# A change to a kernel

A Trainium2 kernel in raw Bass. Each change is traced through the code before it is run; then its result is given, and at the end why.

## The inputs

From the reference program:

~~~python
kernel_name = 'mk_prb_d1_jaxref_r4_7ad9c8'
~~~

The reference program's inputs, by name, type and shape:

~~~text
L0_attn_x: float32 [4, 1024, 256]
L0_attn_qkv_w: float32 [256, 768]
L0_attn_qkv_b: float32 [768]
L0_attn_rq_w: float32 [256, 64]
L0_attn_rq_b: float32 [64]
L0_attn_rkv_w: float32 [256, 128]
L0_attn_rkv_b: float32 [128]
L0_attn_rout_w: float32 [64, 256]
L0_attn_rout_b: float32 [256]
L0_attn_out_w: float32 [256, 256]
L0_attn_out_b: float32 [256]
L0_attn_gl_w: float32 [16, 1]
L0_attn_gr_w: float32 [16, 1]
L0_ffn_gate_w: float32 [64, 256]
L0_ffn_gate_bias: float32 [64]
L0_ffn_We_gate: float32 [64, 256, 128]
L0_ffn_We_up: float32 [64, 256, 128]
L0_ffn_We_down: float32 [64, 128, 256]
L0_ffn_Ws_gate: float32 [256, 128]
L0_ffn_Ws_up: float32 [256, 128]
L0_ffn_Ws_down: float32 [128, 256]
~~~

## The kernel

This version passes the check below. Parts that the changes do not touch are left out, as marked.

~~~python
from contextlib import ExitStack
import concourse.bass as bass
import concourse.mybir as mybir
from concourse.alu_op_type import AluOpType as ALU
ACT = mybir.ActivationFunctionType
AX_X = mybir.AxisListType.X
F32 = mybir.dt.float32
I32 = mybir.dt.int32
U32 = mybir.dt.uint32
BF16 = mybir.dt.bfloat16
P = 128
B, S, D = 4, 1024, 256
T = B * S
NB = T // P
BPS = S // P
DC = D // P
H, HD = 16, 16
HPC = P // HD
NPAIR = H // 2
LD, LH = 64, 4
LHD = LD // LH
VA = HD + 2
# ... lines 23 to 25 left out
NLAT = 64
CH = S // NLAT
LPB = P // CH
PPC = NPAIR // DC
E, F, K = 64, 128, 8
# ... lines 31 to 41 left out
HALF = NB // 2
# ... lines 43 to 46 left out
ROWS = 4
ROUND = 2.0 ** 23
MANY = 9
ZROWS = 4
# ... lines 51 to 53 left out
SCATTER_HALVES = 30
# ... lines 55 to 58 left out
TINY = 1e-30
def build(nc, A, out):
    with ExitStack() as ctx:
        def sb(name, shape, dt=F32):
            return ctx.enter_context(nc.sbuf_tensor(name, shape, dt))
        def ps(name, shape):
            return ctx.enter_context(nc.psum_tensor(name, shape, F32))
        def sem(name):
            return ctx.enter_context(nc.semaphore(name))
        x_all = sb("x_all", [P, NB, D])
        xT_all = sb("xT_all", [P, NB, DC, P])
        wqk = sb("wqk", [P, DC, 2 * D])
        wv = sb("wv", [P, DC, H, HD + 1])
        wrq = sb("wrq", [P, DC, 2 * LD])
        wrkv = sb("wrkv", [P, DC, 2 * LD])
# ... lines 74 to 83 left out
        brv = sb("brv", [P, LD])
# ... lines 85 to 87 left out
        ident = sb("ident", [P, P])
        own_head = sb("own_head", [P, HPC])
        rk_head = sb("rk_head", [P, LH])
        masks = sb("masks", [P, 2, 2 * WIN])
        lat_wide = sb("lat_wide", [P, NLAT - LPB + NLAT])
# ... lines 93 to 100 left out
        table = lambda n: shared_mem[:, n * NB * E:(n + 1) * NB * E].rearrange("p (t e) -> p t e", t=NB)
        ra_t, rb_t, scores_t, sc_t = (table(n) for n in (0, 1, 3, 4))
# ... lines 103 to 105 left out
        rows_in = shared_mem[:, 0:ROWS * K * D].rearrange("p (j k d) -> p j k d", j=ROWS, k=K)
        gbias = sb("gbias", [P, E])
        before = sb("before", [P, P], BF16)
        ones = sb("ones", [P, P], BF16)
        small = sb("small", [P, 4, NB * G])
        top8 = sb("top8", [P, NB, K])
        slot8 = sb("slot8", [P, NB, K])
# ... lines 113 to 120 stand in the diff
        tail_idx = sb("tail_idx", [P, E // EPD], U32)
        total_row = sb("total_row", [1, 1], I32)
        sel_b = sb("sel_b", [P, NB, E], BF16)
        per_e = sb("per_e", [P, 6, E])
# ... lines 125 to 133 left out
        idx_st = sb("idx_st", [P, ROWS, K], U32)
# ... lines 135 to 137 left out
        kT = sb("kT", [P, DC, 2 * P])
        va = sb("va", [P, 2, H, VA])
        v_mid = sb("v_mid", [P, NPAIR, PV])
        oa = sb("oa", [P, H, VA])
# ... lines 142 to 147 stand in the diff
        sm_mem = sb("sm", [P, 8 * D])
        nmax = sb("nmax", [P, 4, 2])
        pr_mem = sb("pr", [P, 8 * D])
        prT_mem = sb("prT", [P, 8 * P])
# ... lines 152 to 154 left out
        lsm, lneg = (small[:, n, :].rearrange("p (h n) -> p h n", h=LH) for n in range(2))
        local, mixed = (small[:, n, :].rearrange("p (h d) -> p h d", h=H) for n in (2, 3))
        lmax = sb("lmax", [P, LH])
        lpr = sb("lpr", [P, LH, NLAT])
        lprT = sb("lprT", [P, 2, P])
        lden = sb("lden", [P, LH])
        lrec = sb("lrec", [P, LH])
# ... lines 162 to 177 left out
        xs = pr_mem[:, 0:XS * 2 * D].rearrange("p (j a d) -> p j a d", j=XS, a=2)
        ys = sm_mem[:, 0:YS * 2 * D].rearrange("p (j a d) -> p j a d", j=YS, a=2)
        xsT = sm_mem[:, YS * 2 * D:(YS + 2) * 2 * D].rearrange("p (j a c t) -> p j a c t", j=2, a=2, c=DC)
# ... lines 181 to 187 stand in the diff
        tg = sb("tg", [F, P])
        sg = sb("sg", [F, P])
        hs = sb("hs", [F, P])
# ... lines 191 to 195 left out
        psT = ps("psT", [P, 2, 512])
        psM = ps("psM", [P, 512])
        psO = ps("psO", [P, 512])
        turn_banks = (psT[:, 0, :], psT[:, 1, :], psM[:], psO[:])
        rank_banks = (psS[:, 0, :], psS[:, 1, :], psT[:, 0, :], psT[:, 1, :])
# ... lines 201 to 220 left out
        xT_kept = sem("xT_kept")
        xn_out = [sem(f"xn_out{j}") for j in range(XN)]
        x_biased = sem("x_biased")
# ... lines 224 to 231 stand in the diff
        q_staged = sem("q_staged")
        q_kept = sem("q_kept")
        k_shifted = sem("k_shifted")
# ... lines 235 to 250 left out
        lat_kv = sem("lat_kv")
# ... lines 252 to 271 left out
        out_ready = sem("out_ready")
        acc_done = sem("acc_done")
# ... lines 274 to 309 left out
        rows_landed = sem("rows_landed")
        weights_kept = sem("weights_kept")
        combine_steps = sem("combine_steps")
        combined = sem("combined")
        slot_rows = nc.dram_tensor("slot_rows", (SLOTS + E * P, D), F32, kind="Internal").ap()
# ... lines 315 to 325 left out
        def _(sp):
# ... lines 327 to 334 left out
            with nc.allow_non_contiguous_dma("biases, one value a partition"):
# ... lines 336 to 356 left out
                ):
                    sp.dma_start(dst, src).then_inc(w_in, 16)
                sp.wait_ge(wrout_cleared, 1)
                sp.dma_start(wrout[LD:LD + 1, 0:D], A["L0_attn_rout_b"].rearrange("(a d) -> a d", a=1)).then_inc(w_in, 16)
# ... lines 361 to 367 left out
            def stage_scatter(j, i, first):
                if not first:
                    sp.wait_ge(scattered[j], 16 * K * i)
# ... lines 371 to 378 left out
            total = sp.value_load(total_row[0:1, 0:1], min_val=T * K // P, max_val=TILES)
            def clear_unused(n):
                rows_of = slot_rows[bass.ds(total * P + n * (P * ZROWS), P * ZROWS), :]
                sp.dma_start(rows_of.rearrange("(p r) d -> p (r d)", r=ZROWS), zeros).then_inc(cleared, 16)
# ... lines 383 to 393 left out
            for j in range(2):
                sp.wait_ge(scattered[j], 16 * K * NB // 2)
            sp.wait_ge(cleared, 16 * (E // ZROWS))
            sp.wait_ge(probs_turned, HALF * NPAIR)
            sp.wait_ge(masked, 2 * HALF * NPAIR)
            sp.wait_ge(probs, 2 * HALF * NPAIR)
# ... lines 400 to 417 left out
            with sp.Fori(0, NB) as i:
                sp.wait_ge(combined, i + 1)
                sp.wait_ge(acc_done, i + 1)
# ... lines 421 to 423 left out
        def _(pool):
            steps = 0
            def after(ins):
                nonlocal steps
                steps += 1
                ins.then_inc(pool_order, 1)
                pool.wait_ge(pool_order, steps)
            def fill(v, value, tests):
                for pattern, base, mult, op in tests:
                    after(nc.gpsimd.affine_select(out=v, in_=v, compare_op=op, fill=value, base=base,
                                                  pattern=pattern, channel_multiplier=mult))
            nc.gpsimd.memset(wrout[LD:P, :], 0.0).then_inc(wrout_cleared, 1)
            pool.wait_ge(wrout_cleared, 1)
            after(nc.gpsimd.memset(ident[:], 0.0))
            fill(ident[:], 1.0, [([[-1, P]], 0, 1, ALU.not_equal)])
# ... lines 439 to 444 stand in the diff
            after(nc.gpsimd.memset(pick[:], 0.0))
            after(nc.gpsimd.memset(pick[:, P - 1:P], 1.0))
            after(nc.gpsimd.memset(first_row[:], 0.0))
# ... lines 448 to 456 left out
            fill(tail_own[:], 0.0, [([[-TBLK, EPD]], 0, 1, ALU.is_ge), ([[TBLK, EPD]], TBLK - 1, -1, ALU.is_ge)])
            after(nc.gpsimd.memset(own_head[:], HD ** -0.5))
            fill(own_head[:], 0.0, [([[-HD, HPC]], 0, 1, ALU.is_ge), ([[HD, HPC]], HD - 1, -1, ALU.is_ge)])
            after(nc.gpsimd.memset(rk_head[:], LHD ** -0.5))
            fill(rk_head[:], 0.0, [([[-LHD, LH]], 0, 1, ALU.is_ge), ([[LHD, LH]], LHD - 1, -1, ALU.is_ge)])
            units = lambda x: x.rearrange("p (u t) -> p u t", u=2)
            second = gate_mul[:, 0:2 * WIN]
            for rows_of, shift in ((masks[:, 1, :], 0), (second, UQ)):
                after(nc.gpsimd.memset(rows_of, 0.0))
                fill(units(rows_of), NEG, [([[0, 2], [1, WIN]], shift, -1, ALU.is_ge), ([[0, 2], [-1, WIN]], P - 1 - shift, 1, ALU.is_ge)])
                fill(units(rows_of)[:, 0, :], NEG, [([[1, WIN]], -1 - shift, 1, ALU.is_ge)])
# ... lines 468 to 472 left out
            fill(lat_wide[:], NEG, [([[-CH, 2 * NLAT - LPB]], CH * (NLAT - LPB) - CH, 1, ALU.is_ge)])
# ... lines 474 to 478 left out
            for par in range(2):
                after(nc.gpsimd.memset(rv[par * NLAT:(par + 1) * NLAT, :, par::2, LHD:LHD + 1], 1.0))
            after(nc.gpsimd.memset(lat[:], 0.0))
            after(nc.gpsimd.memset(lat[:, LD:LD + 1], 1.0))
            pool.wait_ge(w_in, W_ALL)
            nc.gpsimd.tensor_tensor(brkz[:], rk_head[:], brk[:].broadcast_to([P, LH]), ALU.mult).then_inc(consts, 1)
            def gate_column(dst, src, g, n):
# ... lines 486 to 488 left out
                half = HD // 2
                while half > 1:
                    after(nc.gpsimd.tensor_tensor(prod[:, :, 0:half], prod[:, :, 0:half], prod[:, :, half:2 * half], ALU.add))
                    half //= 2
                after(nc.gpsimd.tensor_tensor(dst, prod[:, :, 0], prod[:, :, 1], ALU.add))
# ... lines 494 to 499 left out
            pool.sem_inc(gate_cols, 1)
            with pool.Fori(0, NB // 2) as g:
                for j in range(2):
                    i = g * 2 + j
# ... lines 504 to 526 stand in the diff
            def load_expert(j, e):
                end = pool.value_load(ends_row[0:1, bass.ds(e - RING, 1)], min_val=1, max_val=PAIRS + 1)
                pool.wait_ge(pairs_done, end)
                pool.sem_inc(blocks_begun, 1)
# ... lines 531 to 534 left out
            def announce(j, g):
                pool.wait_ge(weights_in[j], 48 * (g + 1))
                pool.sem_inc(experts_ready, 1)
            def pace(half, pairs, first):
                turned, multiplied = half // 2, half // 2 - 1
                if half % 2 == 0:
                    if not first or turned > 0:
                        pool.wait_ge(probs_turned, pairs + turned)
                        pool.sem_inc(blocks_begun, 1)
                elif not first or multiplied > 0:
                    pool.wait_ge(pv_pair, pairs + multiplied)
                    pool.sem_inc(blocks_begun, 1)
            def scatter(j, g, first=False, last=False):
                i = ROWS * g + j
                if not last:
                    if not first:
                        pool.wait_ge(scattered[(j + 1) % 2], 16 * K * ((ROWS // 2) * g + (j - 3) // 2 + 1))
# ... lines 552 to 554 left out
                pool.sem_inc(blocks_begun, 1)
                for k in range(K):
                    n = j * K + k
                    at = n * SCATTER_HALVES // (ROWS * K)
                    if at != (n - 1) * SCATTER_HALVES // (ROWS * K):
# ... lines 560 to 566 stand in the diff
            for n in range(E // EPD):
                pool.indirect_dma_start(by_tail, bass.IndirectOffsetOnAxis(ap=tail_idx[:, n:n + 1], axis=0),
                                        tail_zeros, None).then_inc(tails_cleared, 16)
            pool.wait_ge(slots_ready, 1)
# ... lines 571 to 580 left out
            pool.sem_inc(experts_ready, RING)
# ... lines 582 to 589 left out
            def announce_rows(j, g):
                pool.wait_ge(rows_ready[j], 16 * K * (g + 1))
                pool.sem_inc(rows_landed, 1)
            def gather(j, g, first=False, last=False):
                i = ROWS * g + j
                if not last:
                    if not first:
                        pool.wait_ge(rows_ready[(j + 1) % ROWS], 16 * K * (g + (j + 1) // ROWS))
                    stage_indices((j + 1) % ROWS, i + 1, NB + i + 1)
                if isinstance(g, int) and g == 0:
                    pool.wait_ge(idx_ready, NB + i + 1)
                    pool.sem_inc(blocks_begun, 1)
                else:
                    pool.wait_ge(combined, i - ROWS + 1)
                    pool.sem_inc(blocks_begun, 1)
                    pool.wait_ge(idx_ready, NB + i + 1)
                    pool.sem_inc(blocks_begun, 1)
                for k in range(K):
                    n = j * K + k
                    if isinstance(g, int) and g == 0:
                        at = n * 3 // 4
                        if at != (n - 1) * 3 // 4:
                            pace(at, HALF * NPAIR, at == 0)
                    else:
                        pace(n - 2 * 5, g * (ROWS * 4) + HALF * NPAIR, False)
# ... lines 615 to 619 left out
            for j in range(2):
                pool.wait_ge(scattered[j], 16 * K * (NB // 2))
# ... lines 622 to 634 left out
        def _(pe):
            mm = nc.tensor.matmul
            pe.wait_ge(gate_in, 32)
            pe.wait_ge(ident_ready, 1)
            for c in range(DC):
                last = nc.tensor.transpose(psM[:, c * E:(c + 1) * E], gate_rows[:, c * P:(c + 1) * P], ident[0:E, 0:E])
            last.then_inc(gw_turned, 1)
            pe.wait_ge(gw_ready, 1)
            def turn_x(m):
                pe.wait_ge(xn_staged, 2 * m + 2)
                if m >= 4:
                    pe.wait_ge(xT_kept, m - 3)
                for n in range(2):
                    for c in range(DC):
                        last = nc.tensor.transpose(turn_banks[m % 4][:, (n * DC + c) * P:(n * DC + c + 1) * P],
                                                   xn_st[:, (2 * m + n) % XN, c * P:(c + 1) * P], ident[:])
                last.then_inc(xn_turned, 1)
            def route(m):
                pe.wait_ge(xT_kept, m + 1)
                for i in (2 * m, 2 * m + 1):
                    for c in range(DC):
                        last = mm(logit_banks[i // PER][:, i % PER * E:(i % PER + 1) * E], xT_all[:, i, c, :], gateT[:, c, :],
                                  start=(c == 0), stop=(c == DC - 1))
                last.then_inc(logits, 1)
            for m in range(NB // 2):
                turn_x(m)
                if m > 0:
                    route(m - 1)
# ... lines 663 to 676 stand in the diff
            sel_flat = sel_b[:].rearrange("p t e -> p (t e)")
            for i in range(NB):
                last = mm(psQ[:, 0:E], pick[:, P - 1 - i:2 * P - 1 - i], sel_b[:, i, :], start=(i == 0), stop=(i == NB - 1))
            last.then_inc(counted, 1)
            for n, bank in enumerate(rank_banks):
                mm(bank, before[:], sel_flat[:, n * 512:(n + 1) * 512], start=True, stop=False)
            pe.wait_ge(count_kept, 1)
            mm(psV[:, 0:E], ones[:], count[:], start=True, stop=True).then_inc(totals_ready, 1)
            for i in range(1, NB):
                mm(rank_banks[i // PER][:, i % PER * E:(i % PER + 1) * E], before[:, i:i + 1].broadcast_to([P, P]), count[:],
                   start=False, stop=False)
            pe.wait_ge(bases_ready, 1)
            for bank in rank_banks:
                last = mm(bank, first_row[:], per_e[:, 1, :].unsqueeze(1).broadcast_to([P, PER, E]), start=False, stop=True)
            last.then_inc(ranks_ready, 1)
            pe.wait_ge(gate_cols, 1)
            def batch(i):
                return bass.ds(i // BPS, 1)
            def project_qk(i, nth):
# ... lines 696 to 698 left out
                for m in range(2 * DC):
                    for c in range(DC):
                        last = mm(psQ[:, m * P:(m + 1) * P], wqk[:, c, m * P:(m + 1) * P], xTs[:, c, :],
                                  start=(c == 0), stop=(c == DC - 1))
                last.then_inc(qk_ready, 1)
            def project_v(i, nth):
                if nth > 1:
                    pe.wait_ge(acc_done, i - 1)
# ... lines 707 to 709 left out
                for c in range(DC):
                    mm(psV[:, 0:D + H], xTs[:, c, :], wv[:, c].rearrange("p h d -> p (h d)"), start=(c == 0), stop=(c == DC - 1))
                for c in range(DC):
                    last = mm(psV[:, D + H:D + H + P], wrq[:, c, :], xTs[:, c, :], start=(c == 0), stop=(c == DC - 1))
                last.then_inc(v_ready, 1)
            def shared(i):
                pe.wait_ge(q_staged, DC * (i + 1))
                pe.wait_ge(k_kept, DC * (i + 1))
                for n, w in enumerate((wsg, wsu)):
                    for c in range(DC):
                        last = mm(psQ[:, n * P:(n + 1) * P], w[:, c, :], xTs[:, c, :], start=(c == 0), stop=(c == DC - 1))
                last.then_inc(sh_ready, 1)
            def turn_mixed(i, live):
                pe.wait_ge(mixed_ready, i + 1)
                if live:
                    pe.wait_ge(v_kept, DC * (i + 2))
                    pe.wait_ge(rq_kept, i + 2)
                else:
                    pe.wait_ge(acc_done, i)
                for c in range(DC):
                    last = nc.tensor.transpose(psV[:, c * P:(c + 1) * P],
                                               mixed.rearrange("p h d -> p (h d)")[:, c * P:(c + 1) * P], ident[:])
                last.then_inc(mixed_turned, 1)
            def out_project(i):
                pe.wait_ge(mixedT_ready, i + 1)
                pe.wait_ge(hs_kept, i + 1)
                for c in range(DC):
                    mm(psV[:, D:2 * D], mixedT[:, c, :], wout[:, c, :], start=(c == 0), stop=False)
                mm(psV[:, D:2 * D], hsT[:], wsd[:], start=False, stop=True).then_inc(out_ready, 1)
            def scores(i, p, nth):
# ... lines 740 to 747 left out
                for u in range(2):
                    last = mm(psS[:, p % 2, u * WIN:(u + 1) * WIN], qz[:, c, u, heads, :].rearrange("p h t -> p (h t)"),
# ... lines 750 to 762 left out
            def values(i, p, nth):
# ... lines 764 to 769 left out
                dst = out_of(p)
# ... lines 771 to 773 left out
                mm(dst[:, 2 * VA:PV], prT[:, p % 2, 2, :], v_of(1), start=False, stop=True).then_inc(pv_pair, 1)
            def latent_scores(i, nth):
# ... lines 776 to 778 left out
                mm(psM[:, 0:LH * NLAT], rqT[:], rkz[:, :, batch(i), :].rearrange("p h b n -> p h (b n)"), start=True, stop=True).then_inc(lat_s, 1)
# ... lines 780 to 791 left out
            def latent_out_turn(i):
                pe.wait_ge(lat_kept, i + 1)
                nc.tensor.transpose(psM[:, 0:P], lat[:], ident[:]).then_inc(lat_oT, 1)
            def latent_project(i):
                pe.wait_ge(latT_ready, i + 1)
                mm(psM[:, D - H:2 * D], latT[:], wrout[:], start=True, stop=True).then_inc(remote_ready, 1)
            def body(i, nth, live=True, tail=True, last_tail=True, ahead=True):
                for s in range(NPAIR):
                    if live:
                        scores(i, s, nth)
                    if s < 2 and tail:
                        turn_probs(i - 1, s + NPAIR - 2, nth - 1)
                    if s >= 2 and live:
                        turn_probs(i, s - 2, nth)
                    if s == 7 and live:
                        latent_turn(i)
                    if s == 0 and tail:
                        latent_out_turn(i - 1)
                    if s == 0 and tail and last_tail:
                        out_project(i - 2)
                    if s == 1 and live:
                        project_v(i, nth)
                    if s == 1 and tail:
                        latent_project(i - 1)
                    if s == 2 and live:
                        shared(i)
                    if s < 3 and tail:
                        values(i - 1, s + NPAIR - 3, nth - 1)
                    if s >= 3 and live:
                        values(i, s - 3, nth)
                    if s == 4 and live:
                        latent_scores(i, nth)
                    if s == 5 and live and ahead:
                        project_qk(i + 1, 2)
                    if s == 7 and live:
                        latent_values(i)
                    if s == 7 and tail:
                        turn_mixed(i - 1, live)
# ... lines 830 to 853 left out
            def gate_up(j, u, first):
# ... lines 855 to 858 left out
                for a in range(2):
                    for n in range(2):
                        for c in range(DC):
                            last = mm(psS[:, j % 2, (2 * a + n) * P:(2 * a + n + 1) * P], wt[j % 2][:, a, c, n * F:(n + 1) * F],
                                      xsT[:, j % 2, a, c, :], start=(c == 0), stop=(c == DC - 1))
                last.then_inc(gu_ready, 1)
            def down(j, u, experts, first):
# ... lines 866 to 868 left out
                for a, e in enumerate(experts):
                    last = mm((psM, psO)[j % 2][:, a * D:(a + 1) * D], hT[:, j % 2, a, :], ring_d[:, e % RING, :],
# ... lines 871 to 897 left out
            pe.sem_inc(pairs_done, 1)
            experts()
            attention(HALF)
        @block.scalar
        def _(act):
# ... lines 903 to 906 left out
            def keep_xT(m):
                act.wait_ge(xn_turned, m + 1)
                nc.scalar.copy(xT_all[:, 2 * m:2 * m + 2, :, :].rearrange("p n c t -> p (n c t)"), turn_banks[m % 4]).then_inc(xT_kept, 1)
# ... lines 910 to 914 left out
            nc.scalar.copy(gateT[:].rearrange("p c e -> p (c e)"), psM[:, 0:DC * E]).then_inc(gw_ready, 1)
# ... lines 916 to 921 left out
                keep_std(n)
            for m in range(PER, NX * PER // 2):
                keep_xT(m)
# ... lines 925 to 938 stand in the diff
                nc.scalar.copy(kT[:, c, 0:P], kT[:, c, P:2 * P]).then_inc(k_shifted, 1)
            def keep_qk(i, c, nth):
                act.wait_ge(qk_ready, i + 1)
                if nth:
                    act.wait_ge(q_kept, DC * (i - 1) + c + 1)
                nc.scalar.activation(qT[:, c, :], psQ[:, c * P:(c + 1) * P], ACT.Identity, bias=bqk[:, c:c + 1]).then_inc(q_staged, 1)
# ... lines 945 to 947 left out
                nc.scalar.activation(kT[:, c, P:2 * P], psQ[:, (DC + c) * P:(DC + c + 1) * P], ACT.Identity,
                                     bias=bqk[:, DC + c:DC + c + 1]).then_inc(k_kept, 1)
            def stage(i, nth):
                if nth:
                    act.wait_ge(sh_ready, i)
                nc.scalar.copy(xTs[:], xT_all[:, bass.ds(i, 1), :, :].rearrange("p a c t -> p (a c) t")).then_inc(xT_staged, 1)
            def shift_v(i, c):
                act.wait_ge(pv_pair, NPAIR * (i - 1) + PPC * (c + 1))
                heads = slice(c * HPC, (c + 1) * HPC)
                nc.scalar.copy(va[:, 0, heads, :], va[:, 1, heads, :])
                nc.scalar.copy(v_mid[UQ:P, c * PPC:(c + 1) * PPC, 2 * VA:PV],
                               va[UQ:P, 1, heads, :].rearrange("p (n b) d -> p n (b d)", b=2)).then_inc(v_shifted, 1)
            def keep_v_mid(i, c):
                act.wait_ge(v_kept, DC * i + c + 1)
                heads = slice(c * HPC, (c + 1) * HPC)
                nc.scalar.copy(v_mid[0:UQ, c * PPC:(c + 1) * PPC, 0:2 * VA],
                               va[0:UQ, 1, heads, :].rearrange("p (n b) d -> p n (b d)", b=2)).then_inc(v_mid_kept, 1)
            def keep_oa(i, c, nth):
# ... lines 966 to 968 left out
                for u in range(2):
                    for b in range(2):
                        r = slice(b * UQ, (b + 1) * UQ)
                        src = (psO[:], psT[:, 1, :])[c][r, 0:PPC * PV].rearrange("p (n w) -> p n w", n=PPC)
                        at = (2 * u + b) * VA
                        last = nc.scalar.copy(oa[u * UQ:(u + 1) * UQ, c * HPC + b:(c + 1) * HPC:2, :], src[:, :, at:at + VA])
                last.then_inc(o_kept, 1)
            def keep_remote(i, nth):
# ... lines 977 to 979 left out
                nc.scalar.copy(remote_z[:], psM[:, D - H:2 * D]).then_inc(remote_kept, 1)
            def gate_tanh(i):
                act.wait_ge(z_ready, i + 1)
                nc.scalar.activation(tz[:], z[:], ACT.Tanh, scale=0.5).then_inc(tz_ready, 1)
            def keep_mixedT(i, nth):
# ... lines 985 to 987 left out
                nc.scalar.copy(mixedT[:].rearrange("p c t -> p (c t)"), psV[:, 0:D]).then_inc(mixedT_ready, 1)
            def shared_tanh(i, nth):
# ... lines 990 to 992 left out
                nc.scalar.activation(tg[:], psQ[:, 0:P], ACT.Tanh, scale=0.5).then_inc(tg_ready, 1)
            def exps(i, p, nth):
# ... lines 995 to 997 left out
                for par in range(2):
                    act.wait_ge(masked, 2 * n + par + 1)
                    nc.scalar.activation(pr[:, p % 4, par, :], sm[:, p % 4, par, :], ACT.Exp,
                                         bias=nmax[:, p % 4, par:par + 1], scale=-1.0).then_inc(probs, 1)
            def keep_prT(i, p, nth):
# ... lines 1003 to 1006 left out
                nc.scalar.copy(prT[:, p % 2].rearrange("p a t -> p (a t)"), psT[:, 0, 0:3 * P]).then_inc(prT_ready, 1)
            def latent_exp(i, nth):
# ... lines 1009 to 1011 left out
                nc.scalar.activation(lpr[:], lneg, ACT.Exp, scale=-1.0).then_inc(lat_p, 1)
            def keep_lprT(i):
                act.wait_ge(lat_turned, i + 1)
                nc.scalar.copy(lprT[:].rearrange("p a t -> p (a t)"), psM[:, 0:2 * P]).then_inc(lprT_ready, 1)
            def keep_latT(i):
                act.wait_ge(lat_oT, i + 1)
                nc.scalar.copy(latT[:], psM[:, 0:P]).then_inc(latT_ready, 1)
            def keep_hs(i, nth):
# ... lines 1020 to 1022 left out
                nc.scalar.copy(hsT[:], hs[:]).then_inc(hs_kept, 1)
            def body(i, nth, live=True, tail=True, ahead=True):
                for s in range(NPAIR):
                    if s == 0 and live and nth:
                        shift_k(i, 1)
                    if s == 5 and live and ahead:
                        shift_k(i + 1, 0)
                    if s == 1 and tail:
                        keep_latT(i - 1)
                        keep_hs(i - 1, nth - 1)
                    if s == 2 and tail:
# ... lines 1034 to 1039 stand in the diff
                        latent_exp(i, nth)
                    if s < 2 and tail:
                        keep_prT(i - 1, s + NPAIR - 2, nth - 1)
                    if s >= 2 and live:
# ... lines 1044 to 1051 stand in the diff
                            stage(i + 1, 1)
                    if live:
                        exps(i, s, nth)
                    if s == 3 and tail:
                        keep_oa(i - 1, 1, nth - 1)
                    if s == 7 and tail:
                        keep_mixedT(i - 1, nth - 1)
                    if s == 7 and live:
                        keep_oa(i, 0, nth)
                    if s == 2 and live:
                        shared_tanh(i, nth)
                    if s == 5 and tail:
                        gate_tanh(i - 1)
                    if s == 0 and live:
                        keep_qk(i, 1, nth)
                    if s == 6 and live and ahead:
                        keep_qk(i + 1, 0, 2)
            def attention(start):
# ... lines 1070 to 1074 left out
                body(start, nth, tail=False)
                body(start + 1, max(nth, 1))
                with act.Fori(start + 2, start + HALF - 1) as i:
                    body(i, 2)
                body(start + HALF - 1, 2, ahead=False)
                body(start + HALF, 2, live=False)
            def keep_tiles(j, u, first):
# ... lines 1082 to 1084 left out
                nc.scalar.copy(xsT[:, j % 2].rearrange("p a c t -> p (a c t)"), psT[:, j % 2, :]).then_inc(xsT_ready, 1)
# ... lines 1086 to 1091 left out
            def keep_weights(j, u, first):
                if not first:
                    act.wait_ge(gu_ready, u - 1)
                for a in range(2):
                    e = act.value_load(expert_row[0:1, bass.ds(2 * u + a, 1)], min_val=0, max_val=E - 1)
                    act.wait_ge(experts_ready, e + 1)
                    last = nc.scalar.copy(wt[j % 2][:, a, :, :], ring_gu[:, e % RING, :, :])
# ... lines 1099 to 1118 left out
            act.wait_ge(masked, 2 * HALF * NPAIR)
            act.wait_ge(pv_pair, HALF * NPAIR)
# ... lines 1121 to 1126 left out
        def _(dve):
            v = nc.vector
            def measure(n):
# ... lines 1130 to 1134 left out
                v.tensor_tensor(mean[:, t], stats[:, t, 1], stats[:, t, 4], ALU.add).then_inc(mv_done, 1)
                v.tensor_tensor(mdif[:, t], stats[:, t, 1], stats[:, t, 4], ALU.subtract).then_inc(mv_done, 1)
                v.tensor_tensor(var[:, t], stats[:, t, 2], stats[:, t, 5], ALU.add).then_inc(mv_done, 1)
# ... lines 1138 to 1142 left out
                v.scalar_tensor_tensor(var[:, t], mdif[:, t], 0.25, var[:, t], ALU.mult, ALU.add).then_inc(mv_done, 1)
# ... lines 1144 to 1154 left out
            def keep_biased(n):
                dve.wait_ge(score_ready, n + 1)
                t = slice(n * PER, (n + 1) * PER)
                v.tensor_tensor(sc_t[:, t, :], scores_t[:, t, :], gbias[:].unsqueeze(1).broadcast_to([P, PER, E]),
                                ALU.add).then_inc(scores_kept, 1)
# ... lines 1160 to 1171 left out
            dve.wait_ge(xT_kept, NB // 2)
            dve.wait_ge(consts, 1)
            dve.wait_ge(w_in, W_ALL)
            def bcast(ap, n, at):
                return ap.unsqueeze(at).broadcast_to([*ap.shape[:at], n, *ap.shape[at:]])
            n_route = 0
            def then(ins):
                nonlocal n_route
                n_route += 1
                ins.then_inc(route_steps, 1)
# ... lines 1182 to 1189 left out
            while n_in > 1:
# ... lines 1191 to 1205 left out
            then(tt(sml(0), high.rearrange("p g e -> p (g e)"), low.rearrange("p g e -> p (g e)"), ALU.add))
            by_token = lambda x: x.rearrange("p (t g) -> p t g", g=G)
            beats = lambda d: by_token(ra_t.rearrange("p t e -> p (t e)")[:, d * NB * G:(d + 1) * NB * G])
            for d in range(1, G):
                last = tt(beats(d)[:, :, 0:G - d], group[:, :, 0:G - d], group[:, :, d:G], ALU.is_ge)
            then(last)
            lost, won = by_token(sml(1)), by_token(sml(3))
            for d in range(1, G):
                tt(lost[:, :, d:G], lost[:, :, d:G], beats(d)[:, :, 0:G - d], ALU.add).then_inc(group_steps, 1)
                tt(won[:, :, 0:G - d], won[:, :, 0:G - d], beats(d)[:, :, 0:G - d], ALU.add).then_inc(group_steps, 1)
# ... lines 1216 to 1222 left out
                last = v.max(top8[:, t, :], ra_t[:, t, :])
            then(last)
            dve.wait_ge(rk_kept, LH)
# ... lines 1226 to 1232 stand in the diff
            then(last)
            tt(sel_b[:], ra_t, rb_t, ALU.not_equal).then_inc(sel_ready, 1)
            dve.wait_ge(counted, 1)
# ... lines 1236 to 1238 left out
            then(ts(e_a, psV[:, 0:E], P / 2 - 0.5, 1.0 / P, ALU.add, ALU.mult))
            then(ts(e_a, e_a, ROUND, None, ALU.add))
            then(ts(n_e, e_a, ROUND, 1.0, ALU.subtract, ALU.max))
            then(v.tensor_copy(e_a, n_e))
            src, dst, d = e_a, e_b, 1
            while d < E:
                v.tensor_copy(dst[:, 0:d], src[:, 0:d])
                then(tt(dst[:, d:], src[:, d:], src[:, 0:E - d], ALU.add))
                src, dst, d = dst, (e_c if dst is e_b else e_b), 2 * d
            ends = src
            then(tt(base, ends, n_e, ALU.subtract))
            ts(base, base, float(P), 1.0, ALU.mult, ALU.add).then_inc(bases_ready, 1)
            tail, other = (x for x in (e_a, e_b, e_c) if x is not ends)
            by_dma = lambda x: x.rearrange("p (n e) -> p n e", e=EPD)
            then(v.scalar_tensor_tensor(by_dma(other), by_dma(ends), float(TBLK), bcast(tail_at[:], E // EPD, 1), ALU.mult, ALU.add))
            then(tt(by_dma(tail), by_dma(other), bcast(tail_own[:], E // EPD, 1), ALU.mult))
            then(v.tensor_reduce(other[:, 0:E // EPD], by_dma(tail), AX_X, ALU.add))
            v.tensor_copy(tail_idx[:], other[:, 0:E // EPD]).then_inc(tails_known, 1)
            then(v.tensor_copy(total_row[:], ends[0:1, E - 1:E]))
            then(ts(e_d[0:1, :], ends[0:1, :], 2.5, 0.5, ALU.add, ALU.mult))
            then(ts(e_d[0:1, :], e_d[0:1, :], ROUND, None, ALU.add))
            then(ts(ends_row[:], e_d[0:1, :], ROUND, None, ALU.subtract))
            then(tt(tile_cmp[:], bcast(ends, QT, 1), bcast(tile_no[:], E, 2), ALU.is_le))
            then(v.tensor_reduce(tile_e[:], tile_cmp[:], AX_X, ALU.add))
# ... lines 1263 to 1277 left out
            def stage_mask(i, blk, nth):
                which = (blk + BPS - 1) // BPS
# ... lines 1280 to 1285 left out
            def mix_step(ins, i, n):
                ins.then_inc(mix_steps, 1)
                return i * MIX + n
            def mix_sums(i):
                dve.wait_ge(o_kept, DC * (i + 1))
                at = mix_step(v.tensor_scalar(den1[:], oa[:, :, VA - 1], TINY, None, ALU.max), i, 1)
                dve.wait_ge(mix_steps, at)
                at = mix_step(v.reciprocal(rec[:], den1[:]), i, 2)
                dve.wait_ge(mix_steps, at)
                mix_step(v.tensor_tensor(zl[:], oa[:, :, HD], rec[:], ALU.mult), i, 3)
                at = mix_step(v.tensor_tensor(local, oa[:, :, 0:HD], bcast(rec[:], HD, 2), ALU.mult), i, 4)
                dve.wait_ge(mix_steps, at)
                dve.wait_ge(remote_kept, i + 1)
                v.tensor_tensor(z[:], zl[:], remote_z[:, D:D + H], ALU.add).then_inc(z_ready, 1)
                mix_step(v.tensor_tensor(dif[:], local, remote, ALU.subtract), i, 5)
            def mix(i):
                dve.wait_ge(tz_ready, i + 1)
                dve.wait_ge(mix_steps, i * MIX + 5)
                v.scalar_tensor_tensor(dif[:], bcast(tz[:], HD, 2), 1.0, dif[:], ALU.add, ALU.mult).then_inc(gdif_ready, 1)
                dve.wait_ge(gdif_ready, i + 1)
                v.scalar_tensor_tensor(mixed, dif[:], 0.5, remote, ALU.mult, ALU.add).then_inc(mixed_ready, 1)
# ... lines 1307 to 1312 left out
            def keep_v(i, c, nth):
# ... lines 1314 to 1317 left out
                v.tensor_tensor(va[:, 1, heads, 0:HD + 1], psV[:, 0:D + H].rearrange("p (h d) -> p h d", h=H)[:, heads, :],
                                bv[:, heads, :], ALU.add).then_inc(v_kept, 1)
            def keep_rq(i, nth):
                if nth:
                    dve.wait_ge(lat_s, i)
                v.tensor_scalar(rqT[:], psV[:, D + H:D + H + P], brq[:], None, ALU.add).then_inc(rq_kept, 1)
            def latent_max(i, blk):
                seen = blk * -LPB + (BPS - 1) * LPB
# ... lines 1326 to 1328 left out
                v.tensor_tensor(lsm, psM[:, 0:LH * NLAT].rearrange("p (h n) -> p h n", h=LH), bcast(lat_wide[:, bass.ds(seen, NLAT)], LH, 1),
                                ALU.add).then_inc(lat_steps, 1)
# ... lines 1331 to 1333 left out
                v.scalar_tensor_tensor(lneg, bcast(lmax[:], NLAT, 2), FLOOR, lsm, ALU.max, ALU.subtract).then_inc(lat_neg, 1)
            def latent_out(i):
                dve.wait_ge(lat_o, i + 1)
                lo = psM[:, 0:LH * (LHD + 1)].rearrange("p (h d) -> p h d", h=LH)
# ... lines 1338 to 1341 left out
                v.tensor_tensor(lat[:, 0:LD].rearrange("p (h d) -> p h d", h=LH), lo[:, :, 0:LHD], bcast(lrec[:], LHD, 2),
                                ALU.mult).then_inc(lat_kept, 1)
            def keep_shared(i, nth):
                dve.wait_ge(tg_ready, i + 1)
                v.scalar_tensor_tensor(sg[:], tg[:], 1.0, psQ[:, 0:P], ALU.add, ALU.mult).then_inc(sh_steps, 1)
# ... lines 1347 to 1350 left out
            def accumulate(i):
                dve.wait_ge(out_ready, i + 1)
                v.tensor_tensor(x_all[:, i, :], psV[:, D:2 * D], x_all[:, i, :], ALU.add).then_inc(acc_done, 1)
            def mask_pair(i, p, nth):
# ... lines 1355 to 1357 left out
                    dve.wait_ge(probs, 2 * (n - 3))
                v.memset(met[:, p % 4:p % 4 + 1], 0.0)
                for u in range(2):
# ... lines 1361 to 1372 stand in the diff
                        accumulate(i - 2)
                    if s == 1 and live:
                        keep_q(i, 1, nth)
                    if s == 2 and live:
                        keep_v(i, 0, nth)
                        keep_rq(i, nth)
                    if s == 3 and live:
                        keep_v(i, 1, nth)
                        keep_shared(i, nth)
                    if s == 4 and tail:
                        mix_sums(i - 1)
                    if s == 5 and live:
                        latent_max(i, blk)
                    if s == 6 and tail:
                        mix(i - 1)
                    if s == 6 and live and ahead:
                        keep_q(i + 1, 0, 2 if nth else 1)
                    if s == 7 and live:
                        latent_out(i)
                    if combining:
                        add_row(i, 2 * s + 1)
            def add_row(i, n):
                combine(2 * (i - HALF - 1) + n // K, 2 * ((i + 1) % 2) + n // K, (n % K,))
            def combine(t, j, terms):
                for k in terms:
                    if k == 0:
                        dve.wait_ge(rows_landed, t + 1)
                    else:
                        dve.wait_ge(combine_steps, (K - 1) * t + k)
                    row = rows_in[:, bass.ds(j, 1), k, :].rearrange("p a d -> p (a d)")
                    ins = v.scalar_tensor_tensor(x_all[:, t, :], row, w8[:, t, k:k + 1], x_all[:, t, :], ALU.mult, ALU.add)
                    ins.then_inc(combine_steps if k < K - 1 else combined, 1)
            def attention(start, combining):
                nth = min(start, 2)
                keep_q(start, 0, nth)
                if combining:
                    for j in range(YS):
                        dve.wait_ge(y_out[j], 16 * (PAIRS // YS))
                    dve.wait_ge(gu_ready, PAIRS)
                body(start, 0, nth, tail=False)
                body(start + 1, 1, max(nth, 1), last_tail=False, combining=combining)
# ... lines 1414 to 1424 stand in the diff
                    dve.wait_ge(pairs_done, u)
                v.tensor_tensor(hT[:, j % 2, :, :], psS[:, j % 2, :].rearrange("p (a n) -> p a n", a=2)[:, :, P:2 * P],
                                sgT[:, j % 2, :, :], ALU.mult).then_inc(h_ready, 1)
            def keep_y(j, u, turn, first):
# ... lines 1429 to 1431 left out
                v.tensor_copy(ys[:, j % YS, :, :].rearrange("p a d -> p (a d)"), (psM, psO)[j % 2][:]).then_inc(y_kept, 1)
# ... lines 1433 to 1437 left out
            def experts():
                dve.wait_ge(experts_known, 16 * QT)
                by_pair = expert_row[:].rearrange("p (u a) -> p u a", a=2)
                v.scalar_tensor_tensor(pair_row[:], by_pair[:, :, 1], float(E), by_pair[:, :, 0], ALU.mult, ALU.add).then_inc(words_ready, 1)
# ... lines 1442 to 1453 left out
            dve.wait_ge(probs, 2 * HALF * NPAIR)
            dve.wait_ge(pv_pair, HALF * NPAIR)
            experts()
            then(v.tensor_reduce(wsum[:], w8[:], AX_X, ALU.add))
            then(ts(wsum[:], wsum[:], 1e-20, None, ALU.add))
            then(v.reciprocal(wsum[:], wsum[:]))
            then(ts(wsum[:], wsum[:], SCALE, None, ALU.mult))
            tt(w8[:], w8[:], bcast(wsum[:], K, 2), ALU.mult).then_inc(weights_kept, 1)
            dve.wait_ge(weights_kept, 1)
            attention(HALF, True)
# ... lines 1464 to 1467 left out
def kernel(**inputs):
# ... lines 1469 to 1476 left out
    out = nc.dram_tensor("out", (B, S, D), F32, kind="ExternalOutput").ap()
# ... lines 1478 to 1480 left out
~~~

## The check

Each version is built for the chip and then run in the instruction-level simulator with its race detector on. The run must end, and the outputs must be finite and agree with the reference within bounds. A version can fail by a data race, a semaphore race, a deadlock, NaN or inf, wrong values, a read of memory that it has not written, or a refusal by the build. The simulator fills memory that was never written with NaN and refuses most reads of bytes that still belong to an earlier tile.

## Change 1, to the kernel above

~~~diff
--- before.py
+++ after.py
@@ -113,8 +113,8 @@
         slot_idx = sb("slot_idx", [P, NB, K], U32)
         w8 = sb("w8", [P, NB, K])
         wsum = sb("wsum", [P, NB])
-        by_chunk = table(2).rearrange("p t e -> p (t e)")[:, 0:NB // B * DC * P // 2]
-        chunk_sums = table(2).rearrange("p t e -> p (t e)")[:, NB // B * DC * P // 2:][:, 0:DC * B * NLAT]
+        rkv_rows = table(2).rearrange("p t e -> p (t e)")[:, 0:4 * P].rearrange("p (j n) -> p j n", j=2)
+        lat_rows = table(2).rearrange("p t e -> p (t e)")[:, 4 * P:8 * P]
         tail_zeros = table(2).rearrange("p t e -> p (t e)")[:, 0:TROWS * D]
         tail_at = sb("tail_at", [P, EPD])
         tail_own = sb("tail_own", [P, EPD])
@@ -142,6 +142,7 @@
         rqT = sb("rqT", [P, P])
         pick = sb("pick", [P, 2 * P - 1], BF16)
         count = sb("count", [P, E], BF16)
+        chunk_of = sb("chunk_of", [P, 3 * NLAT])
         brkz = sb("brkz", [P, LH])
         rkz = sb("rkz", [P, LH, B, NLAT])
         rv = sb("rv", [P, B, LH, LHD + 1])
@@ -181,7 +182,6 @@
         sgT, hT = (prT_mem[:, n * 4 * P:(n + 1) * 4 * P].rearrange("p (j a t) -> p j a t", j=2, a=2)
                    for n in range(2))
         wt = [sb(f"wt{n}", [P, 2, DC, 2 * F]) for n in range(2)]
-        pooledT = wt[0][:].rearrange("p a c n -> p (a c n)").rearrange("p (c b a n) -> p c b a n", c=DC, b=B, a=2)
         zeros = wt[1][:].rearrange("p a c n -> p (a c n)")
         xn_st = sm_mem[:].rearrange("p (j d) -> p j d", j=XN)
         mixedT = sb("mixedT", [P, DC, P])
@@ -224,8 +224,11 @@
         xT_staged = sem("xT_staged")
         masks_staged = sem("masks_staged")
         gdif_ready = sem("gdif_ready")
-        pool_sums = sem("pool_sums")
-        pooled = sem("pooled")
+        chunk_ready = sem("chunk_ready")
+        rkv_ready = sem("rkv_ready")
+        rkv_kept = sem("rkv_kept")
+        lat_summed = sem("lat_summed")
+        lat_rows_kept = sem("lat_rows_kept")
         qk_ready = sem("qk_ready")
         v_ready = sem("v_ready")
         sh_ready = sem("sh_ready")
@@ -439,6 +442,11 @@
             after(nc.gpsimd.memset(eps[:], EPS))
             pool.sem_inc(ident_ready, 1)
             nc.gpsimd.memset(zeros, 0.0).then_inc(zeros_ready, 1)
+            by_batch = chunk_of[:].rearrange("p (r n) -> p r n", n=NLAT)
+            after(nc.gpsimd.memset(chunk_of[:], 1.0 / CH))
+            fill(by_batch, 0.0, [([[0, 3], [-CH, NLAT]], CH * (NLAT - LPB), 1, ALU.is_ge),
+                                 ([[0, 3], [CH, NLAT]], CH * (LPB - NLAT) + CH - 1, -1, ALU.is_ge)])
+            pool.sem_inc(chunk_ready, 1)
             after(nc.gpsimd.memset(ones[:], 1.0))
             after(nc.gpsimd.memset(before[:], 1.0))
             fill(before[:], 0.0, [([[1, P]], -1, -1, ALU.is_ge)])
@@ -504,23 +512,6 @@
                     pool.wait_ge(xn_staged, i + 1)
                     pool.wait_ge(consts, 1)
                     nc.gpsimd.tensor_tensor(x_all[:, i, :], x_all[:, i, :], bout[:], ALU.add).then_inc(x_biased, 1)
-            for b in range(B):
-                pool.wait_ge(xT_kept, (b + 1) * BPS // 2)
-                rows_of = xT_all[:, b * BPS:(b + 1) * BPS, :, :].rearrange("p t c (j k) -> p (t c j) k", k=CH)
-                sums = by_chunk.rearrange("p (g k) -> p g k", k=CH // 2)
-                after(nc.gpsimd.tensor_tensor(sums, rows_of[:, :, 0:CH // 2], rows_of[:, :, CH // 2:CH], ALU.add))
-                half = CH // 4
-                while half > 1:
-                    after(nc.gpsimd.tensor_tensor(sums[:, :, 0:half], sums[:, :, 0:half], sums[:, :, half:2 * half], ALU.add))
-                    half //= 2
-                pair = by_chunk.rearrange("p (t c j k) -> p t c j k", t=BPS, c=DC, k=CH // 2)
-                for c in range(DC):
-                    dst = chunk_sums.rearrange("p (c b t j) -> p c b t j", c=DC, b=B, j=LPB)[:, c, b, :, :]
-                    ins = nc.gpsimd.tensor_tensor(dst, pair[:, :, c, :, 0], pair[:, :, c, :, 1], ALU.add)
-                    if b == B - 1 and c == DC - 1:
-                        ins.then_inc(pool_sums, 1)
-                    else:
-                        after(ins)
             def stage_indices(j, t, n):
                 pool.sem_inc(blocks_begun, 1)
                 nc.gpsimd.tensor_copy(idx_st[:, j, :], slot_idx[:, t, :]).then_inc(idx_ready, 1)
@@ -560,7 +551,7 @@
                         pace(at, g * (SCATTER_HALVES // 2), isinstance(g, int) and g == 0)
                     pool.indirect_dma_start(slot_rows, bass.IndirectOffsetOnAxis(ap=idx_st[:, j, k:k + 1], axis=0),
                                             x_out_st[:, j % 2, :], None).then_inc(scattered[j % 2], 16)
-            pool.wait_ge(pooled, DC)
+            pool.wait_ge(lat_kv, 1)
             after(nc.gpsimd.memset(tail_zeros, 0.0))
             pool.wait_ge(tails_known, 1)
             by_tail = slot_rows.rearrange("(n r) d -> n (r d)", r=TROWS)
@@ -663,14 +654,33 @@
             route(NB // 2 - 1)
             pe.wait_ge(w_in, W_ALL)
             pe.wait_ge(consts, 1)
-            pe.wait_ge(pooled, DC)
-            for c in range(DC):
-                mm(psM[:, 0:B * NLAT], wrkv[:, c, :], pooledT[:, c, :, 0, :], start=(c == 0), stop=(c == DC - 1))
+            pe.wait_ge(chunk_ready, 1)
+            pe.wait_ge(xT_kept, NB // 2)
+            rkv_banks = (psT[:, 1, :], psM[:])
+            def project_rkv(m):
+                if m >= 2:
+                    pe.wait_ge(rkv_kept, m - 1)
+                for n in range(2):
+                    for c in range(DC):
+                        last = mm(rkv_banks[m % 2][:, n * P:(n + 1) * P], xT_all[:, 2 * m + n, c, :], wrkv[:, c, :],
+                                  start=(c == 0), stop=(c == DC - 1))
+                last.then_inc(rkv_ready, 1)
+            def sum_chunks(m):
+                pe.wait_ge(rkv_kept, m + 1)
+                for n in range(2):
+                    b, t = divmod(2 * m + n, BPS)
+                    at = NLAT - LPB - LPB * t
+                    last = mm(psO[:, b * P:(b + 1) * P], chunk_of[:, at:at + P], rkv_rows[:, m % 2, n * P:(n + 1) * P],
+                              start=(t == 0), stop=(t == BPS - 1))
+                last.then_inc(lat_summed, 1)
+            for m in range(NB // 2):
+                project_rkv(m)
+                if m > 0:
+                    sum_chunks(m - 1)
+            sum_chunks(NB // 2 - 1)
+            pe.wait_ge(lat_rows_kept, 1)
             for b in range(B):
-                at = B * NLAT + b * LD
-                for c in range(DC):
-                    last = mm(psM[:, at:at + LD], pooledT[:, c, b, :, :].rearrange("p a n -> p (a n)"), wrkv[:, c, LD:2 * LD],
-                              start=(c == 0), stop=(c == DC - 1))
+                last = nc.tensor.transpose(psT[:, 0, b * P:(b + 1) * P], lat_rows[:, b * P:(b + 1) * P], ident[:])
             last.then_inc(lat_kv, 1)
             pe.wait_ge(rk_kept, LH + 2)
             pe.wait_ge(sel_ready, 1)
@@ -925,14 +935,17 @@
                 if m % 2 == 1 and m >= NX * PER // 2 - 6:
                     keep_scores((m - NX * PER // 2 + 6) // 2)
             keep_scores(NX - 1)
-            act.wait_ge(pool_sums, 1)
-            for a in range(2):
-                nc.scalar.activation(pooledT[:, :, :, a, :], chunk_sums.rearrange("p (c b n) -> p c b n", c=DC, b=B), ACT.Copy,
-                                     scale=1.0 / CH).then_inc(pooled, 1)
+            for m in range(NB // 2):
+                act.wait_ge(rkv_ready, m + 1)
+                if m >= 2:
+                    act.wait_ge(lat_summed, m - 1)
+                nc.scalar.copy(rkv_rows[:, m % 2, :], (psT[:, 1, 0:2 * P], psM[:, 0:2 * P])[m % 2]).then_inc(rkv_kept, 1)
+            act.wait_ge(lat_summed, NB // 2)
+            nc.scalar.copy(lat_rows, psO[:]).then_inc(lat_rows_kept, 1)
             act.wait_ge(lat_kv, 1)
             act.wait_ge(consts, 1)
             for h in range(LH):
-                nc.scalar.activation(rkz[:, h, :, :].rearrange("p b n -> p (b n)"), psM[:, 0:B * NLAT], ACT.Identity,
+                nc.scalar.activation(rkz[:, h, :, :], psT[:, 0, :].rearrange("p (b n) -> p b n", b=B)[:, :, 0:NLAT], ACT.Identity,
                                      bias=brkz[:, h:h + 1], scale=rk_head[:, h:h + 1]).then_inc(rk_kept, 1)
             def shift_k(i, c):
                 act.wait_ge(s_ready, NPAIR * (i - 1) + PPC * (c + 1))
@@ -1034,6 +1047,8 @@
                         keep_remote(i - 1, nth - 1)
                     if s == 1 and live and nth:
                         shift_v(i, 0)
+                    if s == 3 and live:
+                        keep_v_mid(i, 0)
                     if s == 3 and live and nth:
                         shift_v(i, 1)
                     if s == 6 and live:
@@ -1044,8 +1059,6 @@
                         keep_prT(i, s - 2, nth)
                     if s == 7 and live:
                         keep_lprT(i)
-                    if s == 3 and live:
-                        keep_v_mid(i, 0)
                     if s == 4 and live:
                         keep_v_mid(i, 1)
                         if ahead:
@@ -1226,7 +1239,7 @@
             for par in range(2):
                 r = slice(par * NLAT, (par + 1) * NLAT)
                 tt(rv[r, :, par::2, 0:LHD],
-                   psM[r, B * NLAT:2 * B * NLAT].rearrange("p (b h d) -> p b h d", b=B, h=LH)[:, :, par::2, :],
+                   psO[r, :].rearrange("p (b w h d) -> p b w h d", b=B, w=2, h=LH)[:, :, 1, par::2, :],
                    bcast(brv[r, :].rearrange("p (h d) -> p h d", h=LH)[:, par::2, :], B, 1), ALU.add).then_inc(rk_kept, 1)
             for t in range(NB):
                 last = v.match_replace(rb_t[:, t, :], top8[:, t, :], ra_t[:, t, :], -1.1 * FILL)
@@ -1361,12 +1374,17 @@
                     v.tensor_tensor_reduce(sm[:, p % 4, u, :], psS[:, p % 2, u * WIN:(u + 1) * WIN],
                                            mask[:, u * WIN:(u + 1) * WIN], -1.0, -FLOOR, ALU.add, ALU.min,
                                            nmax[:, p % 4, u:u + 1]).then_inc(masked, 1)
-            def body(i, blk, nth, live=True, tail=True, ahead=True, last_tail=True, combining=False):
+            def body(i, blk, nth, live=True, tail=True, ahead=True, last_tail=True, combining=False, closing=False):
                 if live:
                     stage_mask(i, blk, nth)
                 for s in range(NPAIR):
                     if live:
                         mask_pair(i, s, nth)
+                    if closing and s in (1, 2, 5, 7):
+                        n = (1, 2, 5, 7).index(s)
+                        if n == 0:
+                            dve.wait_ge(acc_done, NB - 1)
+                        combine(NB - 2 + n // 2, 2 + n // 2, range(n % 2 * 4, n % 2 * 4 + 4))
                     if combining:
                         add_row(i, 2 * s)
                     if s == 0 and tail and last_tail:
@@ -1414,11 +1432,10 @@
                 with dve.Fori(start + 2, start + HALF - 1) as i:
                     body(i, i % BPS, 2, combining=combining)
                 body(start + HALF - 1, BPS - 1, 2, ahead=False, combining=combining)
-                body(start + HALF, None, 2, live=False)
+                body(start + HALF, None, 2, live=False, closing=combining)
+                if combining:
+                    dve.wait_ge(combined, NB)
                 accumulate(start + HALF - 1)
-                if combining:
-                    for n in range(2):
-                        combine(NB - 2 + n, 2 + n, range(K))
             def make_h(j, u, first):
                 dve.wait_ge(silu_ready, u + 1)
                 if not first:
~~~

### Trace

1. Hunks in order.
 - `by_chunk`, `chunk_sums` become `rkv_rows` (table(2) columns 0:512, two slots of 256) and `lat_rows` (512:1024). `tail_zeros` still starts at column 0 of table(2).
 - New SBUF `chunk_of` [P,192] fp32, 768 bytes. `pooledT`, an alias of `wt[0]`, goes.
 - Semaphores `pool_sums`, `pooled` go; `chunk_ready`, `rkv_ready`, `rkv_kept`, `lat_summed`, `lat_rows_kept` come.
 - Pool builds `chunk_of`, loses the chunk loop, and waits `lat_kv` 1 before `tail_zeros`.
 - PE: `project_rkv` into psT[:,1] and psM, `sum_chunks` into psO, transposes into psT[:,0].
 - ACT: 16 copies to `rkv_rows`, a copy to `lat_rows`, `rkz` from psT[:,0]; `keep_v_mid(i, 0)` moves up in slot 3.
 - DVE: `rv` from psO; the last two combines move into the closing body, with a wait on `combined` NB before the last `accumulate`.

2. Constants: T=4096, NB=32, BPS=8, DC=2, CH=1024/64=16, LPB=8, E=64, K=8, HALF=16. table(2) holds NB*E=2048 columns, so 8*P=1024 fits. `lat_rows` is 512 wide and psO is 512 wide.

3. `chunk_of` values. With r ignored, the first test keeps p + 16*56 - 16n >= 0, so n <= 56 + p/16. The second keeps 16n - 896 + 15 - p >= 0, so n >= 56 + floor(p/16). Hence 1/16 at n = 56 + p//16, in each of three 64-column repeats. For t=0, `at`=56: column m of the slice is chunk_of column 56+m, hot when (56+m) mod 64 = 56 + p//16, so m = p//16 or 64 + p//16. For t=7, `at`=0: m = 56 + p//16 and 120 + p//16. Largest end is 56+128=184 <= 192. So output row m holds chunk m mod 64, duplicated for both partition halves, as the old `a` axis did.

4. psO after `sum_chunks`: out[m, b*128+n] = mean over the chunk of xT^T @ wrkv, column n. Columns 0:64 are rk, 64:128 rv. DVE reads `(b w h d)` with w=2, h=4, d=16: 4*2*4*16=512, w=1 selects 64:128. Shape after `[:, :, 1, par::2, :]` is b,h,d, as before. The k part: transpose gives psT[:,0] partition n, column b*128+m; columns 0:64 are chunks. Partitions 0:64 are rk dims and 64:128 rv dims. The old form computed lhsT `wrkv[:, c, :]` across all 128 rows too, so the same rows stand, with `rk_head` scaling. `rkz[:, h, :, :]` is [P,B,NLAT], matching `[P,4,64]`. Values agree.

5. Accumulation groups. In psO, groups for b run one after another: b=0 ends at m=3, then b=1 starts and clears the bank's bits; b=0 is complete, its data stays. In rkv banks, n=0 finishes before n=1 starts. Does anything else own psO, psT[:,1] or psM then? psM is a turn bank (m%4==2) and psT, psO likewise. PE waits `xT_kept` NB//2=16, so all turn evacuations by ACT are complete. Are logit banks among them? `logit_banks` is not printed; 32 tiles of 64 columns take four banks, and the turn banks take psT, psM, psO, so psS plus psQ/psV remain. Keeping turn banks separate implies that logits lie elsewhere.

6. rkv slot protocol. PE `project_rkv(m)`, m>=2, waits `rkv_kept` >= m-1: copy m-2 done, bank m%2 free. ACT copy m waits `rkv_ready` m+1 and, m>=2, `lat_summed` m-1: sum m-2 done, slot free. PE order: project 0, project 1, sum 0 (rkv_kept 1), project 2 (rkv_kept 1), sum 1 (rkv_kept 2), project 3 (2). ACT copy 2 waits rkv_ready 3 and lat_summed 1. No cycle. Last: sum 15 waits rkv_kept 16. PE writes bank m%2 while ACT reads the other: different banks. psO is read only after `lat_summed` 16.

7. ACT reads psO for `lat_rows`, and DVE reads psO for `rv`. Do they overlap on one bank? DVE waits, in program order, on `rk_kept, LH` = 4 first. The four increments come only from ACT's `rkz` activations, after `lat_kv`, which follows `lat_rows_kept`. Order closed. The transposes write psT[:,0]; its last reader was ACT's turn copy, covered by `xT_kept` 16. Then PE waits `rk_kept` LH+2=6 before ranks in psT, so ACT and DVE reads precede `rank_banks`.

8. Does a semaphore race arise on `rk_kept`: ACT adds 4, DVE adds 2 after waiting 4. The wait at 4 can be met by ACT only, since DVE's are later. Unchanged.

9. The region table(2): who else uses shared_mem 4096:6144? `ra_t, rb_t` are tables 0 and 1, `scores_t, sc_t` 3 and 4. Omitted lines 93 to 100 and 103 to 105 may name others. The former users were also in the range: `by_chunk` spanned NB//B*DC*P//2 = 8*2*128/2=1024 columns and `chunk_sums` 2*4*64=512, so 0:1536. The new ones lie in 0:1024, but at a different time: ACT begins copy 0 after its last `keep_scores`, the old Pool work's own first wait was `xT_kept` 4, behind the `x_biased` loop. By `xT_kept` alone, a later start. Finish is bounded by `lat_kv`, and `rv`, `rank_banks` follow. Does a DVE routing step touch table(2) in this window? Old DVE routing ran concurrently with Pool sums, ordered only by `rk_kept`; DVE before `rk_kept` could overlap either version equally, and the lines 1191 to 1205 are unseen. Old last read of `chunk_sums` was ACT's pooled copy; new last read of `lat_rows` is PE's transpose, before `lat_kv`. DVE's post-`rk_kept` work follows it in both.

10. `tail_zeros` on Pool: overwritten after `lat_kv` 1, which follows all `rkv_rows` and `lat_rows` reads by PE. ACT writes precede them. Columns then 0:TROWS*D. Closed.

11. `wt[0]` loses its early user: `keep_weights` is the later writer, no read of `pooledT` remains printed. The masks use `gate_mul`, untouched.

12. Pool loop removal takes the waits `xT_kept` (8 b steps up to 16) with it. Do later Pool instructions rely on them? The x_biased loop waits `xn_staged`. After it, `tail_zeros` waits `lat_kv`, implying PE's `xT_kept` 16. `gate_column` is earlier. `pool_order` counts via `steps`, a Python counter at trace time, so removal keeps it consistent. The `chunk_of` `after`s sit after `zeros_ready`, a memset not awaited, on another buffer. `chunk_ready` increments after `after` waited completion, and PE waits it. In `fill`, each affine_select is in place with `after`. Good.

13. Matmul operands: xT_all [P,P] stationary fp32, wrkv moving fp32; `chunk_of` fp32 with fp32 `rkv_rows`. No mixed dtype. `wrkv` arrival is by `w_in`, W_ALL. Precision changes only in rounding.

14. PE's psT[:,1] and psM writes, `gateT` copy from psM was finished before `xT_kept`. Other DVE readers of psM before? None printed before `lat_steps`. After this, psM is used by `latent_scores`, much later.

15. ACT `keep_v_mid(i,0)` now before `shift_v(i,1)` and `keep_prT(i,1)` in slot 3. It waits `v_kept` DC*i+1, made by DVE `keep_v(i,0)` in DVE slot 2. DVE slot 2 comes after mask_pair(i,2), whose need from ACT is `probs` 2*(n-3): pairs up to n-4 or so, done by ACT slots before. `keep_v` c=0 waits on unseen lines, plausibly `v_ready`, and `v_shifted` from `shift_v(i,0)` (ACT slot 1). PE `project_v` is in slot 1. Does v_ready need something from ACT at slot 3? PE slot 1 comes after `turn_probs(i-1,7)`, requiring ACT's exps of i-1. PE slot 2 work is `shared`, not before `v_ready`. So no cycle.
 Data: `keep_v_mid` writes v_mid[0:UQ, pairs 0:4, 0:2*VA]; what orders PE's earlier readers `values(i-1, 0..3)`? `shift_v(i,0)` in slot 1 waits `pv_pair` NPAIR*(i-1)+4, on the same queue, before. For c=0 that covers it. In the moved position `shift_v(i,1)` is not needed for c=0. It reads va[0:UQ,1,heads 0:8] written by `v_kept`. For the start of the second half, nth=2, shift still happens. `shift_v(i,1)` waits `pv_pair` 8*i, i.e. values(i-1,7), issued in PE slot 2: PE does that regardless of `v_mid_kept`. Values(i,0) in PE slot 3 needs `v_mid_kept`. Fine. Does the count semantics of `v_shifted`/`v_mid_kept` change? Separate semaphores, order within each kept.

16. Closing body on DVE: `body(start+HALF, None, 2, live=False, closing=combining)`, s=1: dve waits `acc_done` 31. `accumulate(i-2)` with i=32 runs at s=0 giving acc_done 31 (accumulate(30), count 31). It is an earlier instruction on the same queue, so it is met. But does `accumulate(30)` need `out_ready` 31 from PE `out_project(30)` in closing slot 0: yes, `last_tail` default. OK.

17. Which row of x_all: combine(30,2,0..3) at s=1, (30,2,4..7) at s=2, (31,3,0..3) at s=5, (31,3,4..7) at s=7. `n//2` for n=0,1 is 0, for 2,3 is 1; `n%2*4` correct. Each k>0 waits `combine_steps` 7t+k: for t=30, k=1: 211. Total before = 7*30=210, k=0 increments to 211. k=7 waits 217, increments `combined` to 31. For t=31 k=0 waits only `rows_landed` 32; k=1 waits 218. `combined` reaches 32.
 Accumulates: x_all[:,31] is now combined first and then accumulated; addition order only. Is the accumulate after combine ordered? `combined` >= NB waits before `accumulate(31)`. The combine k=0 of t=31 follows accumulate(30) of another row; x_all[31] was last written by `x_biased`, long ago. 

18. Who else waits on these? Sync stores row i after `combined` i+1 and `acc_done` i+1: both needed, so row 31 is stored after both. Pool `gather` waits `combined` i-3: combined 31 for the last? i max 31 gives 28; fine. Does `rows_landed` 31 and 32 depend on closing work? Pool's `announce_rows` waits `rows_ready` and Pool's `pace` in the last group waits `probs_turned`/`pv_pair`. This is the hazard: pacing g=7, n up to 31: half = n-10 up to 21, pairs = 7*16+128=240; odd half 21: multiplied = 21//2-1 = 9, so pv_pair 249; half 20: turned 10, probs_turned 250. Total pairs 256.

19. DVE at closing s=1 waits `rows_landed` 31. For which must Pool have passed pace for rows up to j=2 (and maybe later, depending on when announce is placed; those lines are omitted). The pair counts needed, 249/250, are before NPAIR*32=256. Are pairs up to 250 reachable while DVE is stalled at closing s=1? PE live body i=31 does turn_probs(31, 0..5), values(31,0..4): probs_turned 254, pv_pair 253 in the live body, all needing only DVE work of body 31. So 249/250 are reached. PE's slot 7 `turn_mixed(30)` needs DVE's mix(30) in body 31 s=6. No dependence on closing. Idle of DVE in closing cannot block Pool.

20. Gather dependence on `combined`: last group i=28..31 wait combined 25..28; add_row in body i=17..31 gives 2*(i-17)+..: through i=31, t=28,29, so combined 30 before closing. Good. Do the s=5 combines, stalled on `rows_landed` 32, block something Pool needs? No, by step 19.

21. Rows buffer j: 2+n//2 for t=30 is 30%4=2, t=31 is 3. Right. Does DVE's closing combine share PSUM? SBUF only. Race with Pool gather into slot 2: no later gather.

22. ACT/PE in closing wait for DVE `mix_sums(31)` s=4, `mix` s=6; combine placed before merely delays. PE `out_project(31)` comes in unseen tail lines and needs mixedT; independent.
 Could `accumulate(31)` be needed before combined by PE? `turn_mixed(31)`, live False, waits acc_done 31 (i=31): given.
 First half closing: start 0, combining False, closing False: unchanged; no extra wait.

23. The wait `combined` NB by DVE versus Sync's wait: monotone, single incrementer. `acc_done` wait monotone too.

24. Space: 768 bytes per partition more and no other growth; the total cannot be formed because lines are omitted. Five new semaphores, two fewer: growth of 3; the printed names do not let the total be formed.

25. x_all access on Pool: `x_biased` for tiles is unaffected. Also, `stage_indices` after removal now issues earlier, but only after `slots_ready`.

26. Weighing: the riskiest new accesses are the double-buffered `rkv_rows` with psT/psM, closed by `if m >= 2: act.wait_ge(lat_summed, m - 1)` and `pe.wait_ge(rkv_kept, m - 1)`, and the deferred `accumulate(31)`, closed by `dve.wait_ge(combined, NB)`. The unseen owners of table(2) and `logit_banks` leave some doubt. The forecast is that this version passes.

Verdict before the run: it passes the check (chance of passing: 82 in 100).

### Result

The version passed the check. It also gave the right result on a Trainium2 chip.

## Why change 1 passed

A near version failed with a data race:

~~~text
RaceCondition: Single-core race (core 0)
READ(x_all) without proper synchronization with prior op WRITE(x_all) which is DVE instruction #3099, but this READ is only synchronized with DVE instructions through #3097.
Prior Instruction I-9253 : DVE TensorTensor wait:S[out_ready]>=31 out=[dt.float32@x_all_set+7680:[[8192, 128], [1, 256]]] in=[dt.float32@psV_set+256:[[512, 128], [1, 256]], dt.float32@x_all_set+7680:[[8192, 128], [1, 256]]] op=AluOpType.add  update:S[acc_done]++1
[cut]
~~~

From that version to this one:

~~~diff
--- before.py
+++ after.py
@@ -1383,4 +1383,6 @@
                     if closing and s in (1, 2, 5, 7):
                         n = (1, 2, 5, 7).index(s)
+                        if n == 0:
+                            dve.wait_ge(acc_done, NB - 1)
                         combine(NB - 2 + n // 2, 2 + n // 2, range(n % 2 * 4, n % 2 * 4 + 4))
                     if combining:
@@ -1432,4 +1434,6 @@
                 body(start + HALF - 1, BPS - 1, 2, ahead=False, combining=combining)
                 body(start + HALF, None, 2, live=False, closing=combining)
+                if combining:
+                    dve.wait_ge(combined, NB)
                 accumulate(start + HALF - 1)
             def make_h(j, u, first):
~~~

The riskiest place is the start of the closing combines. On DVE, `accumulate(i - 2)` at slot 0 with i = 32 writes `x_all[:, 30, :]`, and slot 1 runs `combine(30, 2, ...)`, whose first instruction reads that row. Its k = 0 branch waits only on `rows_landed`, which says nothing about accumulate(30)'s write. `dve.wait_ge(acc_done, NB - 1)` waits for 31, the count that accumulate(30) itself brings.

The near version lacked that wait. Its message names the add with `S[out_ready]>=31`, output at `x_all_set+7680` (30 × 256), `S[acc_done]++1`, and a READ synchronized only through #3097 against write #3099. The reading instruction is cut, but is likely the k = 0 combine of row 30.

The rule comes from the message and the Trainium skill's Vector engine page: the DRAIN does not make a same-engine read after write safe. A semaphore wait is one of the remedies that page lists, and it is the one used here.

The second restored wait, `dve.wait_ge(combined, NB)`, does the same for row 31: the last combine writes it and `accumulate(start + HALF - 1)` reads it. The message does not reach that pair; omitting this wait alone was not run. The kernel before the change accumulated row 31 after the closing body and combined row 30 later still; what separated accumulate(31) from row 31's combine there was the chain of row 30's waits on `combine_steps`.

The trace in hindsight. The forecast was right. Steps 16, 17 and 26 decided it, but only in part: step 16 treated the `acc_done` wait as a question of whether it is met, and never said that it orders the read of row 30 after the write. Step 26 named the other wait, for row 31, as closing one of the two riskiest accesses, and did not name this one. Step 12 is false: "8 b steps up to 16"; B is 4, so the removed loop had four waits, at 4, 8, 12 and 16. Steps 5 and 9 rested on left-out lines (`logit_banks`, other owners of table(2)), and step 15 guessed at the waits in `keep_v`. The pass settles for the simulator that these raise no race, and the chip's right result agrees.

To carry over. When an in-place update is moved directly behind another update of the same row on the Vector engine, check that a semaphore wait or an explicit drain covers the earlier write; program order does not, nor does a wait on another engine's semaphore whose increment does not follow that write, such as `rows_landed` here.
